# Expert and shared gate/up products moved from fp32 matmuls to split fp32r matmuls, with on-chip buffers re-laid out to hold the high and low halves

A Trainium2 kernel in raw Bass, reviewed for correctness before it was run.

## The reference

~~~python
import numpy as np
import jax
import jax.numpy as jnp
def _softmax(x, axis=-1):
    return jax.nn.softmax(x, axis=axis)
def _gelu(x):
    return jax.nn.gelu(x, approximate=True)
def _silu(x):
    return jax.nn.silu(x)
def _sigmoid(x):
    return jax.nn.sigmoid(x)
def _layernorm(x, axis=-1, eps=1e-05):
    m = jnp.mean(x, axis=axis, keepdims=True)
    v = jnp.var(x, axis=axis, keepdims=True)
    return (x - m) / jnp.sqrt(v + eps)
def _scatter_add(tgt, idx, src, axis=0):
    return tgt.at[idx].add(src)
def _segment_sum(src, seg, n):
    return jax.ops.segment_sum(src, seg, n)
kernel_name = 'mk_prb_d1_jaxref_r8_bfec6f'
def setup_inputs(seed: int=0):
    np.random.seed(seed)
    _w = jnp.asarray
    def _L0_attn_setup():
        import jax, jax.numpy as jnp
        import numpy as np
        HEAD_NUM = 16
        NEG_BIG = 1000000.0
        key = jax.random.key(seed)
        ks = jax.random.split(key, 5)
        E = 128
        B, S = (1, 512)
        x = jax.random.normal(ks[0], (B, S, E), dtype=jnp.float32)
        W1 = jax.random.normal(ks[1], (E, 3 * E), dtype=jnp.float32) * (1.0 / np.sqrt(E))
        b1 = jax.random.normal(ks[2], (3 * E,), dtype=jnp.float32) * 0.02
        Wp = jax.random.normal(ks[3], (E, E), dtype=jnp.float32) * (1.0 / np.sqrt(E))
        bp = jax.random.normal(ks[4], (E,), dtype=jnp.float32) * 0.02
        return {'x': x, 'W1': W1, 'b1': b1, 'Wp': Wp, 'bp': bp}
    _L0_attn_in = _L0_attn_setup()
    def _L0_ffn_setup():
        import jax, jax.numpy as jnp
        import numpy as np
        TOP_K = 2
        def _ffn(x, gw, uw, dw):
            return jax.nn.silu(x @ gw.T) * (x @ uw.T) @ dw.T
        key = jax.random.key(seed)
        ks = jax.random.split(key, 8)
        w = lambda k, shape: jax.random.normal(k, shape, jnp.float32) * 0.02
        return dict(x=jax.random.normal(ks[0], (4, 256, 128), jnp.float32), gate_w=w(ks[1], (8, 128)), expert_gate=w(ks[2], (8, 352, 128)), expert_up=w(ks[3], (8, 352, 128)), expert_down=w(ks[4], (8, 128, 352)), shared_gate=w(ks[5], (352, 128)), shared_up=w(ks[6], (352, 128)), shared_down=w(ks[7], (128, 352)))
    _L0_ffn_in = _L0_ffn_setup()
    _d = {'L0_attn_x': _L0_attn_in['x'], 'L0_attn_W1': _L0_attn_in['W1'], 'L0_attn_b1': _L0_attn_in['b1'], 'L0_attn_Wp': _L0_attn_in['Wp'], 'L0_attn_bp': _L0_attn_in['bp'], 'L0_ffn_gate_w': _L0_ffn_in['gate_w'], 'L0_ffn_expert_gate': _L0_ffn_in['expert_gate'], 'L0_ffn_expert_up': _L0_ffn_in['expert_up'], 'L0_ffn_expert_down': _L0_ffn_in['expert_down'], 'L0_ffn_shared_gate': _L0_ffn_in['shared_gate'], 'L0_ffn_shared_up': _L0_ffn_in['shared_up'], 'L0_ffn_shared_down': _L0_ffn_in['shared_down']}
    _x0 = _d['L0_attn_x']
    _d['L0_attn_x'] = jax.random.normal(jax.random.fold_in(jax.random.key(seed), 1), (8, 512, 128), dtype=_x0.dtype)
    del _x0
    return _d
def reference(L0_attn_x, L0_attn_W1, L0_attn_b1, L0_attn_Wp, L0_attn_bp, L0_ffn_gate_w, L0_ffn_expert_gate, L0_ffn_expert_up, L0_ffn_expert_down, L0_ffn_shared_gate, L0_ffn_shared_up, L0_ffn_shared_down):
    def _L0_attn_ref(x, W1, b1, Wp, bp):
        import jax, jax.numpy as jnp
        import numpy as np
        HEAD_NUM = 16
        NEG_BIG = 1000000.0
        B, S, E = x.shape
        H = HEAD_NUM
        d = E // H
        dk = jnp.asarray(d, x.dtype) ** 0.5
        h = x @ W1 + b1
        h = jnp.swapaxes(h.reshape(B, S, H, 3 * d), 1, 2)
        q, k, v = (h[..., :d], h[..., d:2 * d], h[..., 2 * d:])
        w = jnp.einsum('bhqd,bhkd->bhqk', q, k) / dk
        mask = jnp.tril(jnp.ones((S, S), dtype=x.dtype))
        w = jax.nn.softmax(w * mask - (1.0 - mask) * NEG_BIG, axis=-1)
        a = jnp.einsum('bhqk,bhkd->bhqd', w, v)
        a = jnp.swapaxes(a, 1, 2).reshape(B, S, E)
        return a @ Wp + bp
    def _L0_ffn_ref(x, gate_w, expert_gate, expert_up, expert_down, shared_gate, shared_up, shared_down):
        import jax, jax.numpy as jnp
        import numpy as np
        TOP_K = 2
        def _ffn(x, gw, uw, dw):
            return jax.nn.silu(x @ gw.T) * (x @ uw.T) @ dw.T
        B, S, H = x.shape
        xf = x.reshape(-1, H)
        T = xf.shape[0]
        E = expert_gate.shape[0]
        shared = _ffn(xf, shared_gate, shared_up, shared_down)
        logits = xf @ gate_w.T
        probs = jax.nn.softmax(logits, axis=-1)
        topw, topi = jax.lax.top_k(probs, TOP_K)
        topw = topw / (topw.sum(-1, keepdims=True) + 1e-20)
        comb = jnp.zeros((T, E), xf.dtype).at[jnp.arange(T)[:, None], topi].add(topw)
        def body(acc, ws):
            gw, uw, dw, wcol = ws
            return (acc + _ffn(xf, gw, uw, dw) * wcol[:, None], None)
        routed, _ = jax.lax.scan(body, jnp.zeros_like(xf), (expert_gate, expert_up, expert_down, comb.T))
        return (shared + routed).reshape(B, S, H)
    x = L0_attn_x
    xn = _layernorm(x, axis=-1)
    x = x + _L0_attn_ref(xn, L0_attn_W1, L0_attn_b1, L0_attn_Wp, L0_attn_bp) + _L0_ffn_ref(xn, L0_ffn_gate_w, L0_ffn_expert_gate, L0_ffn_expert_up, L0_ffn_expert_down, L0_ffn_shared_gate, L0_ffn_shared_up, L0_ffn_shared_down)
    return x
_drawn_inputs = setup_inputs
def setup_inputs(seed=0):
    import zlib
    import numpy as np
    out = dict(_drawn_inputs(seed))
    spreads = {}
    factors = {'L0_attn_b1': 17.328,
     'L0_attn_bp': 15.961,
     'L0_ffn_gate_w': 8.0,
     'L0_ffn_expert_gate': 8.0,
     'L0_ffn_expert_up': 8.0,
     'L0_ffn_expert_down': 8.0,
     'L0_ffn_shared_gate': 5.959,
     'L0_ffn_shared_up': 5.908,
     'L0_ffn_shared_down': 5.937}
    for name, (base, spread) in spreads.items():
        noise = np.random.default_rng([zlib.crc32(name.encode()), seed]).standard_normal(out[name].shape)
        drawn = base * np.exp(spread * noise) if base else spread * noise
        out[name] = jnp.asarray(drawn.astype(out[name].dtype))
    for name, factor in factors.items():
        out[name] = (out[name] * factor).astype(out[name].dtype)
    return out
~~~

## The kernel before

This version passed the check below.

Parts that the change does not touch are left out, as marked.

~~~python
from contextlib import ExitStack
import concourse.bass as bass
from concourse import mybir
F32 = mybir.dt.float32
F32R = mybir.dt.float32r
BF16 = mybir.dt.bfloat16
I32 = mybir.dt.int32
U32 = mybir.dt.uint32
ALU = mybir.AluOpType
ACT = mybir.ActivationFunctionType
AX = mybir.AxisListType
P = 128
E = 128
B, S = 8, 512
T = B * S
H = 16
D = E // H
NB = S // P
NT = T // P
HG = 4
NG = H // HG
NX = 8
F = 352
FC = 3
FR = F - 2 * P
NTILE = 2 * T // P + NX
SLOTS = NTILE * P
NPAIR = NTILE // 2
PR = 2 * P
SCALE = float(D) ** -0.5
EPS = 1e-5
NEG = -1.0e30
NU = 11
ST_KB = [0, 0, 0, 0, 1, 1, 1, 1, 2, 2, 3]
ST_HEADS = [[0], [1], [2], [3], [0], [1], [2], [3], [0, 1], [2, 3], [0, 1, 2, 3]]
MX_QB = [0, 1, 1, 2, 2, 2, 2, 3, 3, 3, 3]
MX_HEADS = [[0, 1, 2, 3], [0, 1], [2, 3], [0], [1], [2], [3], [0], [1], [2], [3]]
UB = NG * NU
AHEAD = NU + 6
AV_UNITS = [4, 8, 10, 11]
PRIME_AO, PRIME_T, PRIME_F, PRIME_ATOUT = 2, 2, 1, 1
def attention_moe_kernel(nc, x, w_qkv, b_qkv, w_out, b_out, gate_w, e_gu, e_down, s_gu, s_down, out):
    x_tok = x.rearrange("b s e -> (b s) e")
    out_tok = out.rearrange("b s e -> (b s) e")
    q_rows = nc.dram_tensor("q_rows", [H, 3 * D, S], F32, kind="Internal").ap()
    k_rows = nc.dram_tensor("k_rows", [H, 3 * D, S], F32, kind="Internal").ap()
    sorted_x = nc.dram_tensor("sorted_x", [SLOTS, E], F32, kind="Internal").ap()
    sorted_y = nc.dram_tensor("sorted_y", [SLOTS, E], F32, kind="Internal").ap()
    att_T = nc.dram_tensor("att_T", [B, E, S], F32, kind="Internal").ap()
    with ExitStack() as ctx:
        def sb(name, shape, dt=F32, stack=ctx):
            return stack.enter_context(nc.sbuf_tensor(name, shape, dt))
        def ps(name, shape, stack=ctx):
            return stack.enter_context(nc.psum_tensor(name, shape, F32))
        def sem(name):
            return ctx.enter_context(nc.semaphore(name))
# ... lines 57 to 76 left out
        lg = sb("lg", [P, NT, NX])
        bn = sb("bn", [P, NT, 6])
        mv = sb("mv", [P, NT, 2])
        var = sb("var", [P, NT])
        std = sb("std", [P, NT])
        rstd = sb("rstd", [P, NT])
        newton = sb("newton", [P, NT])
        primed = sb("primed", [P, 6])
        attn = ExitStack()
        q_bd, k_st = [], []
        for i in range(2):
            q_bd.append(sb(f"q_bd{i}", [P, H, S], F32R, attn))
            k_st.append(sb(f"k_st{i}", [P, NG, S], F32R, attn))
        v32 = [sb(f"v32_{i}", [P, NB, H, 32], F32, attn) for i in range(2)]
        q_hi = sb("q_hi", [P, S], F32R, attn)
        q_lo = sb("q_lo", [P, S], F32R, attn)
        k_hi = sb("k_hi", [P, S], F32R, attn)
        k_lo = sb("k_lo", [P, S], F32R, attn)
        vT = sb("vT", [P, S], F32, attn)
        av_sb = [sb(f"av_sb{i}", [P, S], F32, attn) for i in range(2)]
        a_tok = sb("a_tok", [P, NB, E], F32, attn)
        a_T = sb("a_T", [P, S], F32, attn)
        neg_max = sb("neg_max", [P, NG, HG, NB], F32, attn)
        m_row = [sb(f"m_row{g}", [HG * NB, P], F32R, attn) for g in range(NG)]
        one_row = sb("one_row", [1, S], F32, attn)
        inv_sum = sb("inv_sum", [P, NB * HG], F32, attn)
        logit = sb("logit", [P, NT, NX], F32, attn)
        prob = sb("prob", [P, NT, NX], F32, attn)
        cand = sb("cand", [P, NT, NX], F32, attn)
        hot = [sb(f"hot{c}", [P, NT, NX], F32, attn) for c in range(2)]
        hot_bf = sb("hot_bf", [P, NT + 1, NX], BF16, attn)
        rank = sb("rank", [P, NT + 1, NX], F32, attn)
        four = sb("four", [P, NT, NX // 2], F32, attn)
        two = sb("two", [P, NT, NX // 4], F32, attn)
        slot = sb("slot", [P, NT, NX], F32, attn)
        best = [sb(f"best{c}", [P, NT], F32, attn) for c in range(2)]
        pick = sb("pick", [P, NT], F32, attn)
        slot_f = sb("slot_f", [P, 2, NT], F32, attn)
        rows_i = sb("rows_i", [P, NX], I32, attn)
        rows_f = sb("rows_f", [P, NX], F32, attn)
        end_row = sb("end_row", [P, NX], F32, attn)
        base_row = sb("base_row", [P, NX], F32, attn)
        past = sb("past", [1, NTILE, NX], F32, attn)
        tile_f = sb("tile_f", [1, NTILE], F32, attn)
        first = ExitStack()
        x_all = sb("x_all", [P, NT, E], F32, first)
        first.close()
        probs = sb("probs", [P, NU, S], F32, attn)
        attn.close()
        ffn = ExitStack()
        egu = sb("egu", [P, NX, 2, F], F32, ffn)
        edn = sb("edn", [P, NX, FC, E], F32, ffn)
        sb("rest_of_batch_buffers", [P, (H + NG) * S - NX * (2 * F + FC * E)], F32, ffn)
        xg = [sb(f"xg{i}", [P, 2, E], F32, ffn) for i in range(2)]
        xgT = [sb(f"xgT{i}", [P, 2, P], F32, ffn) for i in range(2)]
        sg = sb("sg", [P, 2, F], F32, ffn)
        hid = sb("hid", [P, 2, F], F32, ffn)
        hidT = [sb(f"hidT{i}", [P, FC, 2, P], F32, ffn) for i in range(2)]
        y_sb = [sb(f"y_sb{i}", [P, 2, E], F32, ffn) for i in range(2)]
        s_sig = sb("s_sig", [P, FC, S], F32, ffn)
        s_hid = [sb(f"s_hid{i}", [P, FC, S], F32, ffn) for i in range(2)]
        a_in = [sb(f"a_in{i}", [P, S], F32, ffn) for i in range(2)]
        x_in = [sb(f"x_in{i}", [P, NB, E], F32, ffn) for i in range(2)]
        resT = sb("resT", [P, S], F32, ffn)
        picked = [sb(f"picked{i}", [P, 2, NB, E], F32, ffn) for i in range(2)]
        o_sb = [sb(f"o_sb{i}", [P, NB, E], F32, ffn) for i in range(2)]
        ffn.close()
        bank = [ps(f"bank{i}", [P, S]) for i in range(8)]
        st_bank, mx_bank, av_bank = bank[0:2], bank[2:4], bank[4:6]
        row_bank, proj_bank = bank[6], bank[7]
        x_ld = [sem(f"x_ld{i}") for i in range(4)]
        ones_ld = [sem(f"ones_ld{i}") for i in range(2)]
        w_early, w_late, egu_ld = sem("w_early"), sem("w_late"), sem("egu_ld")
        consts, cleared, ones_set = sem("consts"), sem("cleared"), sem("ones_set")
        fill_done = sem("fill_done")
        stats, std_done = sem("stats"), sem("std_done")
        vec_p, stat1, o_half = sem("vec_p"), sem("stat1"), sem("o_half")
        xn_done, xT_done, xnT_done = sem("xn_done"), sem("xT_done"), sem("xnT_done")
        lg_done, lg_kept = sem("lg_done"), sem("lg_kept")
        vec = sem("vec")
        z_ready, e_ready, hot_ready, count_done, counts_kept, base_ready, routed = (
            sem(n) for n in ("z_ready", "e_ready", "hot_ready", "count_done", "counts_kept", "base_ready", "routed"))
# ... lines 159 to 177 left out
        def half(b, par, n):
            if isinstance(b, int):
                return (b + n) // 2
            return b[1] + (par + n) // 2
        def at(b, par):
            return b if isinstance(b, int) else 2 * b[1] + par
        def shift(t, par, d):
            if isinstance(t, int):
                return t + d, (t + d) % 2
# ... lines 187 to 190 left out
        def _(sp):
            for i in range(4):
# ... lines 193 to 195 left out
                if i == 0:
                    sp.dma_start(gate[:], gate_w).then_inc(w_early, 16)
                    sp.dma_start(wqkv[:], w_qkv).then_inc(w_early, 16)
                    sp.dma_start(bqkv[:], b_qkv).then_inc(w_early, 16)
            def constant_rows(par):
                for g in range(NG):
                    sp.dma_start(k_st[par][P - 1:P, g, :].bitcast(F32), one_row[:]).then_inc(ones_ld[par], 16)
            sp.wait_ge(ones_set, 1)
            sp.wait_ge(cleared, 1)
# ... lines 205 to 212 left out
            def split_rows_in(b, par):
# ... lines 214 to 216 left out
                for j in range(HG):
                    strip = slice(32 * j, 32 * j + 3 * D)
                    sp.dma_start(q_bd[par][strip, j:H:HG, :].bitcast(F32), loads_of(q_rows)[j]).then_inc(qk_ld[par], 16)
                    sp.dma_start(k_st[par][strip, :, :].bitcast(F32), loads_of(k_rows)[j]).then_inc(qk_ld[par], 16)
            def max_row_in(b, par, g):
                n = at(b, par)
                sp.wait_ge(m_ready, sp.snap(NG * n + g + 1))
                sp.dma_start(q_bd[par][P - 1:P, HG * g:HG * (g + 1), :].bitcast(F32), m_row[g][:].bitcast(F32)).then_inc(m_ld[g], 16)
            split_rows_out(0, 0)
            sp.wait_ge(cleared, 2)
# ... lines 227 to 229 left out
            for i in range(2):
                sp.dma_start(sorted_x.rearrange("(p k) e -> p (k e)", p=P)[:, i * half_rows:(i + 1) * half_rows],
                             q_bd[1][:, 0:half_rows // S, :].bitcast(F32).rearrange("p h s -> p (h s)")).then_inc(fill_done, 16)
            sp.wait_ge(qk_ld[0], 16 * 2 * HG)
            max_row_in(0, 0, 0)
            split_rows_out(1, 1)
# ... lines 236 to 238 left out
            for g in range(1, NG - 1):
                max_row_in(0, 0, g)
            sp.dma_start(wout[:], w_out).then_inc(w_late, 16)
            sp.dma_start(bout[:], b_out).then_inc(w_late, 16)
            sp.dma_start(sgu[:], s_gu).then_inc(w_late, 16)
            sp.dma_start(sdn[:, 0:2, :], s_down[0:2 * P, :].rearrange("(c f) e -> f c e", f=P)).then_inc(w_late, 16)
            sp.dma_start(sdn[0:FR, 2, :], s_down[2 * P:F, :]).then_inc(w_late, 16)
            def attention(b, par, more, more2):
                n = at(b, par)
                nxt, _ = shift(b, par, 1)
# ... lines 249 to 252 left out
                if more2:
                    sp.wait_ge(qk_ld[1 - par], sp.snap(16 * 2 * HG * (half(b, par, 1) + 1)))
                    split_rows_out(nxt2, par)
                if more:
# ... lines 257 to 261 left out
                    max_row_in(nxt, 1 - par, 2)
                dst = sp.snap(n * E) if not isinstance(n, int) else n * E
                sp.wait_ge(aT_ready, sp.snap(n + 1 + PRIME_ATOUT))
                sp.dma_start(att_T.rearrange("b e s -> (b e) s")[bass.ds(dst, E), :], a_T[:]).then_inc(aT_st, 16)
            with sp.Fori(0, B // 2 - 1) as i:
                for par in range(2):
                    attention(("r", i), par, True, True)
            attention(B - 2, 0, True, False)
            sp.wait_ge(st_done, UB * (B - 1))
            sp.dma_start(egu[:], e_gu).then_inc(egu_ld, 16)
            for c in range(2):
                sp.dma_start(edn[:, :, c, :], e_down[:, c * P:(c + 1) * P, :].rearrange("x f e -> f x e")).then_inc(egu_ld, 16)
            sp.dma_start(edn[0:FR, :, 2, :], e_down[:, 2 * P:F, :].rearrange("x f e -> f x e")).then_inc(egu_ld, 16)
            attention(B - 1, 1, False, False)
            sp.wait_ge(scattered, 16 * 2 * NT)
            sp.wait_ge(f_done, B + PRIME_F)
            sp.wait_ge(aT_st, 16 * (B + 1))
            def pair_rows(t, n):
                start = sp.snap(n * PR) if not isinstance(n, int) else n * PR
                return t[bass.ds(start, PR), :].rearrange("(k p) e -> p k e", p=P)
            for t in range(2):
                sp.dma_start(xg[t][:], pair_rows(sorted_x, t)).then_inc(xg_ld[t], 16)
# ... lines 284 to 298 left out
            def last_in(b, par):
                n = at(b, par)
                src = n * E if isinstance(n, int) else sp.snap(n * E)
                tok = n * S if isinstance(n, int) else sp.snap(n * S)
                sp.dma_start(a_in[par][:], att_T.rearrange("b e s -> (b e) s")[bass.ds(src, E), :]).then_inc(s_ld[par], 16)
                sp.dma_start(x_in[par][:], x_tok[bass.ds(tok, S), :].rearrange("(n p) e -> p n e", p=P)).then_inc(s_ld[par], 16)
            def last_out(b, par):
                n = at(b, par)
                tok = n * S if isinstance(n, int) else sp.snap(n * S)
                sp.wait_ge(o_sum, sp.snap(n + 1))
                sp.dma_start(out_tok[bass.ds(tok, S), :].rearrange("(n p) e -> p n e", p=P), o_sb[par][:]).then_inc(o_st[par], 16)
            for b in range(2):
                last_in(b, b)
# ... lines 312 to 317 left out
            for par in range(2):
                sp.wait_ge(o_st[par], 16 * (B // 2))
                sp.wait_ge(y_st[par], 16 * (NPAIR // 2))
        @block.gpsimd
        def _(pool):
# ... lines 323 to 330 left out
            ins.then_inc(cleared, 1)
            pool.memset(q_bd[0][:].bitcast(F32), 0.0).then_inc(cleared, 1)
            pool.memset(mask_qk[:], 0.0)
            pool.memset(before[:], 1.0)
# ... lines 335 to 347 left out
            pool.iota(tile_start[:], pattern=[[P, NTILE]], base=0, channel_multiplier=0,
                      allow_small_or_imprecise_dtypes=True).then_inc(consts, 1)
            pool.memset(q_bd[1][:].bitcast(F32), 0.0).then_inc(cleared, 1)
            each = [P, NT, NX]
            chain = [0]
# ... lines 353 to 360 left out
            def mask_block(n, g, kb):
# ... lines 362 to 366 left out
                pool.affine_select(out=diag, in_=diag, compare_op=ALU.is_ge, fill=0.0, base=0,
                                   pattern=[[0, HG // heads], [0, heads], [1, P]], channel_multiplier=-1).then_inc(masked, 1)
            for kb in range(NB):
                mask_block(0, 0, kb)
# ... lines 371 to 376 left out
            def scatter(n):
                for c in range(2):
                    pool.indirect_dma_start(sorted_x, bass.IndirectOffsetOnAxis(ap=slot_idx[:, c, n:n + 1], axis=0),
                                            xn_rows[:, n, :], None).then_inc(scattered, 16)
            pool.wait_ge(routed, 1)
            pool.wait_ge(fill_done, 32)
            for b in range(B):
                for k in range(NG):
                    g = (k + 1) % NG
                    n = b if g else b + 1
                    for kb in range(NB):
                        if n < B:
                            mask_block(n, g, kb)
                        if kb == 1:
                            scatter(b * NB + k)
            for par in range(2):
                pool.wait_ge(y_st[par], 16 * (NPAIR // 2))
            for b in range(B):
                par = b % 2
                if b >= 2:
                    pool.wait_ge(o_sum, b - 1)
                for n in range(NB):
                    for c in range(2):
                        pool.indirect_dma_start(picked[par][:, c, n, :], None, sorted_y,
                                                bass.IndirectOffsetOnAxis(ap=slot_idx[:, c, b * NB + n:b * NB + n + 1], axis=0)
                                                ).then_inc(got[par], 16)
        @block.tensor
        def _(pe):
            def project(n, c, done):
                pe.matmul(proj_bank[:], wqkv[:, c, :], xnT[:, bass.ds(n * S, S)], start=True, stop=True).then_inc(done, 1)
            def v_transposes(n):
                pe.wait_ge(v_biased, n + 1)
# ... lines 409 to 411 left out
            def max_unit(n, par, u):
# ... lines 413 to 426 left out
                diag = dst[:, 0:nh * w].rearrange("p (h w) -> p h w", h=nh)[:, :, qb * P:w]
                pe.matmul(diag, ident_bf[:], mask_qk[:, 0:nh, :], start=False, stop=True, skip_group_check=True).then_inc(mx_done, 1)
            def max_transposes(n, g):
                pe.wait_ge(red_done, n * UB + NU * (g + 1))
                pe.transpose(row_bank[0:HG * NB, 0:P], neg_max[:, g].rearrange("p h n -> p (h n)"), ident[:]).then_inc(m_tr, 1)
            def score_unit(n, par, g, u):
                kb, heads = ST_KB[u], ST_HEADS[u]
# ... lines 434 to 441 left out
            def value_bundle(n, par, g, kb):
# ... lines 443 to 451 left out
                ins.then_inc(av_done, 1)
            def to_tokens(n, g, more):
                pe.wait_ge(av_out, n * NG + g + 1 + PRIME_AO)
                if more or g == 0:
# ... lines 456 to 461 left out
            def to_features(n):
                pe.wait_ge(a_done, (n + 1) * NG)
                for k in range(NB):
                    ins = pe.transpose(row_bank[:, k * P:(k + 1) * P], a_tok[:, k, :], ident[:])
                ins.then_inc(f_done, 1)
            def x_transposes(b):
                pe.wait_ge(xn_done, b + 1)
# ... lines 469 to 549 left out
            pe.wait_ge(ones_ld[1], 16 * NG)
            def attention(b, par, more, more2):
                n = at(b, par)
                for k in range(NG):
                    g = (k + 1) % NG
                    sn, spar = (n, par) if g else (n + 1, 1 - par)
                    for u in range(NU):
# ... lines 557 to 562 left out
                        if more:
                            if k == 0 and u == 0:
                                pe.wait_ge(qk_ld[1 - par], 16 * 2 * HG * (half(b, par, 1) + 1))
                            max_unit(n + 1, 1 - par, k * NU + u)
                        if u == 0:
# ... lines 568 to 597 left out
                for par in range(2):
                    attention(("r", i), par, True, True)
            attention(B - 2, 0, True, False)
            attention(B - 1, 1, False, False)
            g_bank, u_bank = bank[0:2], bank[2:4]
            xgT_bank, hidT_bank, y_bank = bank[4], bank[5:7], bank[7]
            pe.wait_ge(aT_ready, B + PRIME_ATOUT)
            pe.wait_ge(exp_done, B * UB)
            pe.wait_ge(columns_set, 2)
            pe.wait_ge(egu_ld, 16 * 4)
            pe.wait_ge(w_late, 16 * 5)
            def load_columns(step):
                clamped = "DVE clamps the expert before it multiplies"
                _, cols = nc.values_load_multi_w_load_instructions(
                    columns[0:1, bass.ds(step, 1), :].rearrange("o s c -> o (s c)"), engines=[mybir.EngineType.PE], min_val=0,
                    max_val=(NX - 1) * 2 * F, skip_runtime_bounds_check_because=clamped)
                return [c if k < 2 else nc.s_assert_within(c, 0, (NX - 1) * FC * E, skip_runtime_bounds_check_because=clamped)
                        for k, c in enumerate(cols)]
            def x_step(t, par):
                n = at(t, par)
                pe.wait_ge(xg_ld[par], 16 * (half(t, par, 0) + 1))
                for k in range(2):
                    ins = pe.transpose(xgT_bank[:, k * P:(k + 1) * P], xg[par][:, k, :], ident[:])
                ins.then_inc(xg_tr, 1)
            def gate_up(t, par, cols):
                pe.wait_ge(xgT_done, at(t, par) + 1)
                w = egu[:].rearrange("p x a f -> p (x a f)")
                for k in range(2):
                    pe.matmul(g_bank[k][:, 0:F], xgT[par][:, k, :], w[:, bass.ds(cols[k], F)], start=True, stop=True)
                    pe.matmul(u_bank[k][:, 0:F], xgT[par][:, k, :], w[:, bass.ds(cols[k] + F, F)], start=True, stop=True).then_inc(gu_done, 1)
            def down(t, par, cols):
                n = at(t, par)
                pe.wait_ge(hidT_done, n + 1)
                if not (isinstance(n, int) and n == 0):
                    pe.wait_ge(y_out, n)
                w = edn[:].rearrange("p x c e -> p (x c e)")
                for k in range(2):
                    for c in range(FC):
                        m = min(P, F - c * P)
# ... lines 637 to 639 left out
            def hid_transposes(t, par):
                pe.wait_ge(hid_done, 2 * at(t, par) + 2)
                for k in range(2):
                    for c in range(FC):
# ... lines 644 to 646 left out
                ins.then_inc(hid_tr, 1)
            def after_gate_up(t, par, has_next, has_t, has_1):
                if has_next or has_1:
                    cols = load_columns(at(t, par) + 1)
# ... lines 651 to 660 left out
            after_gate_up(0, 0, True, True, False)
            after_gate_up(1, 1, True, True, True)
            with pe.Fori(1, NPAIR // 2 - 1) as i:
                for par in range(2):
                    after_gate_up(("r", i), par, True, True, True)
            for t in range(NPAIR - 2, NPAIR + 1):
                after_gate_up(t, t % 2, t + 1 < NPAIR, t < NPAIR, True)
            res_bank, tok_bank = bank[6], bank[7]
            pe.wait_ge(y_out, NPAIR)
            def shared_up(t, par):
                n = at(t, par)
                for c in range(FC):
                    m = min(P, F - c * P)
                    if not (isinstance(n, int) and n == 0):
                        pe.wait_ge(shid_done, FC * (n - 1) + c + 1)
                    for a in range(2):
                        ins = pe.matmul(bank[2 * c + a][0:m, :], sgu[:, a, c * P:c * P + m], xnT[:, bass.ds(n * S, S)], start=True, stop=True)
                    ins.then_inc(sgu_done, 1)
            def shared_down(t, par):
                n = at(t, par)
                pe.wait_ge(s_ld[par], 32 * (half(t, par, 0) + 1))
                if not (isinstance(n, int) and n == 0):
                    pe.wait_ge(res_out, n)
                pe.matmul(res_bank[:], wout[:], a_in[par][:], start=True, stop=False)
                for c in range(FC):
                    m = min(P, F - c * P)
                    pe.wait_ge(shid_done, FC * n + c + 1)
                    ins = pe.matmul(res_bank[:], sdn[0:m, c, :], s_hid[par][0:m, c, :], start=False, stop=(c == FC - 1))
                ins.then_inc(res_done, 1)
# ... lines 690 to 709 left out
        def _(act):
            def split_high(n, c):
                dst, wr = ((q_hi, q_wr), (k_hi, k_wr))[c]
                act.wait_ge(qk_proj, 2 * n + c + 1)
                if not (isinstance(n, int) and n == 0):
                    act.wait_ge(wr, 48 * n)
                act.activation(dst[:], proj_bank[:], ACT.Identity, bias=bqkv[:, c:c + 1]).then_inc(qk_hi, 1)
            def first_std(i):
                act.wait_ge(stats, i + 1)
                q = slice(i * NT // 4, (i + 1) * NT // 4)
                act.activation(std[:, q], var[:, q], ACT.Sqrt).then_inc(std_done, 1)
            def xT_out(b):
                act.wait_ge(xT_done, b + 1)
                act.activation(xnT[:, b * S:(b + 1) * S], bank[b % 2][:], ACT.Copy).then_inc(xnT_done, 1)
            act.wait_ge(w_early, 48)
            first_std(0)
            xT_out(0)
# ... lines 727 to 737 left out
            act.wait_ge(lg_done, B)
            act.activation(lg[:].rearrange("p n x -> p (n x)"), bank[5][:, 0:NT * NX], ACT.Copy).then_inc(lg_kept, 1)
            act.wait_ge(z_ready, 1)
            act.activation(prob[:], logit[:], ACT.Exp).then_inc(e_ready, 1)
            act.wait_ge(count_done, 1)
            act.activation(rank[:].rearrange("p n x -> p (n x)"), proj_bank[:, 0:(NT + 1) * NX], ACT.Copy).then_inc(counts_kept, 1)
            split_high(1, 0)
            split_high(1, 1)
# ... lines 746 to 752 left out
            def values_out(n, g):
                act.wait_ge(av_done, (n * NG + g + 1) * NB)
                act.wait_ge(t_done, n * NG + g - 1 + PRIME_T)
                act.activation(av_sb[g % 2][:], av_bank[g % 2][:], ACT.Copy).then_inc(av_out, 1)
            def attention(b, par, more, more2):
                n = at(b, par)
                for k in range(NG):
# ... lines 760 to 774 left out
                    attention(("r", i), par, True, True)
            attention(B - 2, 0, True, False)
            attention(B - 1, 1, False, False)
            g_bank, xgT_bank, y_bank = bank[0:2], bank[4], bank[7]
            def x_out(t, par):
                n = at(t, par)
                act.wait_ge(xg_tr, n + 1)
                if not (isinstance(n, int) and n < 2):
                    act.wait_ge(gu_done, 2 * n - 2)
                act.activation(xgT[par][:].rearrange("p k m -> p (k m)"), xgT_bank[:, 0:PR], ACT.Copy).then_inc(xgT_done, 1)
            def sigmoid_part(t, par):
                n = at(t, par)
                for k in range(2):
                    act.wait_ge(gu_done, 2 * n + k + 1)
                    if not (isinstance(n, int) and n < 1):
                        act.wait_ge(hid_done, 2 * n + k - 1)
                    act.activation(sg[:, k, :], g_bank[k][:, 0:F], ACT.Silu).then_inc(sg_done, 1)
            def result(t, par):
                n = at(t, par)
                act.wait_ge(y_done, n + 1)
                if not (isinstance(n, int) and n < 2):
                    act.wait_ge(y_st[par], 16 * half(t, par, 0))
                act.activation(y_sb[par][:].rearrange("p k e -> p (k e)"), y_bank[:, 0:2 * E], ACT.Copy).then_inc(y_out, 1)
            def expert_step(t, par, has_t, has_next, has_1):
                if has_t:
                    sigmoid_part(t, par)
                if has_next:
                    x_out(*shift(t, par, 1))
                if has_1:
                    result(*shift(t, par, -1))
            act.wait_ge(f_done, B + PRIME_F)
            act.wait_ge(aT_st, 16 * (B + 1))
            x_out(0, 0)
            expert_step(0, 0, True, True, False)
# ... lines 809 to 814 left out
            def shared_sigmoid(t, par):
                n = at(t, par)
                for c in range(FC):
                    m = min(P, F - c * P)
                    act.wait_ge(sgu_done, FC * n + c + 1)
                    if not (isinstance(n, int) and n == 0):
                        act.wait_ge(shid_done, FC * (n - 1) + c + 1)
                    act.activation(s_sig[0:m, c, :], bank[2 * c][0:m, :], ACT.Silu).then_inc(ssig_done, 1)
            def result_out(t, par):
                n = at(t, par)
                act.wait_ge(res_done, n + 1)
                if not (isinstance(n, int) and n == 0):
                    act.wait_ge(o_tr, n)
                act.activation(resT[:], bank[6][:], ACT.Identity, bias=bout[:, 0:1]).then_inc(res_out, 1)
            shared_sigmoid(0, 0)
            with act.Fori(0, B // 2 - 1) as i:
# ... lines 831 to 837 left out
        def _(dve):
            chain = [0]
            def link(ins):
                chain[0] += 1
                ins.then_inc(vec, 1)
                dve.wait_ge(vec, chain[0])
            dve.memset(one_row[:], 1.0).then_inc(ones_set, 1)
            link(dve.memset(columns[:], 0))
            for i, (s_, n_) in enumerate(((av_out, PRIME_AO), (t_done, PRIME_T), (f_done, PRIME_F), (aT_ready, PRIME_ATOUT), (aT_st, 16))):
                dve.memset(primed[:, i:i + 1], 0.0).then_inc(s_, n_)
            QT = NT // 4
# ... lines 849 to 853 left out
            def variance(i):
# ... lines 855 to 858 left out
                link(ins)
                dve.tensor_scalar(var[:, q], mv[:, q, 1], EPS, None, ALU.add).then_inc(stats, 1)
            def normal_rows(i):
                q = slice(i * QT, (i + 1) * QT)
# ... lines 863 to 906 left out
            link(dve.tensor_reduce(pick[:], lg[:], AX.X, ALU.max))
            dve.tensor_tensor(logit[:], lg[:], pick[:, :, None].broadcast_to(each), ALU.subtract).then_inc(z_ready, 1)
            dve.wait_ge(consts, 3)
            dve.wait_ge(e_ready, 1)
# ... lines 911 to 936 left out
            def max_rows(n, g):
                dve.wait_ge(m_tr, n * NG + g + 1)
                if not (isinstance(n, int) and n == 0):
                    dve.wait_ge(m_ld[g], 16 * n)
                dve.tensor_copy(m_row[g][:], row_bank[0:HG * NB, 0:P]).then_inc(m_ready, 1)
            def normalise(n, g):
                dve.wait_ge(t_done, n * NG + g + 1 + PRIME_T)
                o = row_bank[:].rearrange("p (n c) -> p n c", c=32)
                dve.reciprocal(inv_sum[:], o[:, :, D]).then_inc(inv_done, 1)
                dve.wait_ge(inv_done, n * NG + g + 1)
                if g == 0:
                    dve.wait_ge(f_done, n + PRIME_F)
                dve.tensor_tensor(a_tok[:, :, g * HG * D:(g + 1) * HG * D].rearrange("p n (h d) -> p n h d", d=D),
                                  row_bank[:].rearrange("p (n h c) -> p n h c", h=HG, c=32)[:, :, :, 0:D],
# ... lines 951 to 969 left out
            link(dve.tensor_copy(rows_f[:], rows_i[:]))
            link(dve.tensor_tensor_scan(end_row[:], ones_f[:], rows_f[:], 0.0, ALU.mult, ALU.add))
            dve.tensor_tensor(base_row[:], end_row[:], rows_f[:], ALU.subtract).then_inc(base_ready, 1)
            tiles = [1, NTILE, NX]
            link(dve.tensor_tensor(past[:], end_row[0:1, None, :].broadcast_to(tiles), tile_start[:, :, None].broadcast_to(tiles), ALU.is_le))
            link(dve.tensor_reduce(tile_f[:], past[:], AX.X, ALU.add))
            pairs = tile_f[:].rearrange("o (p k) -> o p k", k=2)
            dve.tensor_scalar(columns[:, 0:NPAIR, 0:2], pairs, float(NX - 1), float(2 * F), ALU.min, ALU.mult).then_inc(columns_set, 1)
            dve.tensor_scalar(columns[:, 2:NPAIR + 2, 2:4], pairs, float(NX - 1), float(FC * E), ALU.min, ALU.mult).then_inc(columns_set, 1)
            def attention(b, par, more, more2):
                n = at(b, par)
                for k in range(NG):
                    for u in range(NU):
                        s = k * NU + u
                        if more:
                            reduce_unit(n + 1, s)
                        if u == 3 and k == 0:
                            max_rows(n, NG - 1)
                        if u == 3 and k and more:
                            max_rows(n + 1, k - 1)
                        if u == 6:
                            normalise(n, k)
                        if more and s == 4:
                            value_bias(n + 1)
                        if more and s == 8:
                            value_rows(n + 1, 1 - par)
                        if more2 and s == 13:
                            split_low(n + 2, 0)
                        if more2 and s == 18:
                            split_low(n + 2, 1)
                        if u == 9 and k == NG - 1:
                            dve.wait_ge(f_done, n + 1 + PRIME_F)
                            dve.wait_ge(aT_st, 16 * (n + 1))
                            dve.tensor_copy(a_T[:], row_bank[:]).then_inc(aT_ready, 1)
            with dve.Fori(0, B // 2 - 1) as i:
                for par in range(2):
                    attention(("r", i), par, True, True)
            attention(B - 2, 0, True, False)
            attention(B - 1, 1, False, False)
            u_bank, hidT_bank = bank[2:4], bank[5:7]
            def hidden(t, par):
                n = at(t, par)
                if not (isinstance(n, int) and n < 1):
                    dve.wait_ge(hid_tr, n)
                for k in range(2):
                    dve.wait_ge(sg_done, 2 * n + k + 1)
                    dve.tensor_tensor(hid[:, k, :], sg[:, k, :], u_bank[k][:, 0:F], ALU.mult).then_inc(hid_done, 1)
            def hiddenT_out(t, par):
                n = at(t, par)
                dve.wait_ge(hid_tr, n + 1)
                if not (isinstance(n, int) and n < 2):
                    dve.wait_ge(y_done, n - 1)
                dve.tensor_copy(hidT[par][:, 0:2].rearrange("p c k m -> p (c k m)"), hidT_bank[0][:])
                dve.tensor_copy(hidT[par][0:FR, 2].rearrange("p k m -> p (k m)"), hidT_bank[1][0:FR, 0:PR]).then_inc(hidT_done, 1)
            dve.wait_ge(aT_st, 16 * (B + 1))
            for t in range(2):
                hidden(t, t)
                hiddenT_out(t, t)
            with dve.Fori(1, NPAIR // 2) as i:
                for par in range(2):
                    hidden(("r", i), par)
                    hiddenT_out(("r", i), par)
            def shared_hidden(t, par):
                n = at(t, par)
                for c in range(FC):
                    m = min(P, F - c * P)
                    dve.wait_ge(ssig_done, FC * n + c + 1)
                    if c == 0 and not (isinstance(n, int) and n < 2):
                        dve.wait_ge(res_done, n - 1)
                    dve.tensor_tensor(s_hid[par][0:m, c, :], s_sig[0:m, c, :], bank[2 * c + 1][0:m, :], ALU.mult).then_inc(shid_done, 1)
            def add_up(t, par):
                n = at(t, par)
                dve.wait_ge(o_tr, n + 1)
                dve.wait_ge(s_ld[par], 32 * (half(t, par, 0) + 1))
                if not (isinstance(n, int) and n < 2):
                    dve.wait_ge(o_st[par], 16 * half(t, par, 0))
                dve.tensor_tensor(o_sb[par][:], x_in[par][:], bank[7][:].rearrange("p (n e) -> p n e", e=E), ALU.add).then_inc(o_base, 1)
                dve.wait_ge(got[par], 16 * 2 * NB * (half(t, par, 0) + 1))
                dve.wait_ge(o_base, n + 1)
# ... lines 1049 to 1067 left out
_OUTS = [((B, S, E), "float32")]
def kernel(L0_attn_x, L0_attn_W1, L0_attn_b1, L0_attn_Wp, L0_attn_bp, L0_ffn_gate_w, L0_ffn_expert_gate,
# ... lines 1070 to 1085 left out
    for name, a in laid_out.items():
        a = np.ascontiguousarray(a)
        arrays[f"in_{name}"] = a
        args[name] = nc.dram_tensor(f"in_{name}", a.shape, mybir.dt.from_np(a.dtype), kind="ExternalInput").ap()
    (shape, dtype), = _OUTS
    out = nc.dram_tensor("out_0", shape, mybir.dt.from_np(np.dtype(dtype)), kind="ExternalOutput").ap()
# ... lines 1092 to 1095 left out
~~~

## The change

The gate and up projections of the routed and shared experts ran as plain fp32 matmuls. This version splits each operand into an fp32r high part and an fp32r remainder and sums three products, high·high, high·low and low·high, in PSUM. DVE splits the expert weights during the last attention batch, Pool splits `xnT` and the shared weights once attention is over, and ACT and DVE split each gathered pair of token tiles. The even-batch attention buffers are placed first in SBUF, so the expert weights can land there while the last odd batch still runs.

~~~diff
--- before.py
+++ after.py
@@ -82,25 +82,19 @@
         rstd = sb("rstd", [P, NT])
         newton = sb("newton", [P, NT])
         primed = sb("primed", [P, 6])
         attn = ExitStack()
-        q_bd, k_st = [], []
-        for i in range(2):
-            q_bd.append(sb(f"q_bd{i}", [P, H, S], F32R, attn))
-            k_st.append(sb(f"k_st{i}", [P, NG, S], F32R, attn))
-        v32 = [sb(f"v32_{i}", [P, NB, H, 32], F32, attn) for i in range(2)]
+        q_bd, k_st, v32 = [None, None], [None, None], [None, None]
+        def batch_buffers(i):
+            q_bd[i] = sb(f"q_bd{i}", [P, H, S], F32R, attn)
+            k_st[i] = sb(f"k_st{i}", [P, NG, S], F32R, attn)
+            v32[i] = sb(f"v32_{i}", [P, NB, H, 32], F32, attn)
+        batch_buffers(0)
         q_hi = sb("q_hi", [P, S], F32R, attn)
         q_lo = sb("q_lo", [P, S], F32R, attn)
         k_hi = sb("k_hi", [P, S], F32R, attn)
         k_lo = sb("k_lo", [P, S], F32R, attn)
         vT = sb("vT", [P, S], F32, attn)
-        av_sb = [sb(f"av_sb{i}", [P, S], F32, attn) for i in range(2)]
-        a_tok = sb("a_tok", [P, NB, E], F32, attn)
-        a_T = sb("a_T", [P, S], F32, attn)
-        neg_max = sb("neg_max", [P, NG, HG, NB], F32, attn)
-        m_row = [sb(f"m_row{g}", [HG * NB, P], F32R, attn) for g in range(NG)]
-        one_row = sb("one_row", [1, S], F32, attn)
-        inv_sum = sb("inv_sum", [P, NB * HG], F32, attn)
         logit = sb("logit", [P, NT, NX], F32, attn)
         prob = sb("prob", [P, NT, NX], F32, attn)
         cand = sb("cand", [P, NT, NX], F32, attn)
         hot = [sb(f"hot{c}", [P, NT, NX], F32, attn) for c in range(2)]
@@ -117,19 +111,34 @@
         end_row = sb("end_row", [P, NX], F32, attn)
         base_row = sb("base_row", [P, NX], F32, attn)
         past = sb("past", [1, NTILE, NX], F32, attn)
         tile_f = sb("tile_f", [1, NTILE], F32, attn)
+        batch_buffers(1)
+        av_sb = [sb(f"av_sb{i}", [P, S], F32, attn) for i in range(2)]
+        a_tok = sb("a_tok", [P, NB, E], F32, attn)
+        a_T = sb("a_T", [P, S], F32, attn)
+        neg_max = sb("neg_max", [P, NG, HG, NB], F32, attn)
+        m_row = [sb(f"m_row{g}", [HG * NB, P], F32R, attn) for g in range(NG)]
+        one_row = sb("one_row", [1, S], F32, attn)
+        inv_sum = sb("inv_sum", [P, NB * HG], F32, attn)
         first = ExitStack()
         x_all = sb("x_all", [P, NT, E], F32, first)
         first.close()
         probs = sb("probs", [P, NU, S], F32, attn)
         attn.close()
         ffn = ExitStack()
-        egu = sb("egu", [P, NX, 2, F], F32, ffn)
+        egu_lo = sb("egu_lo", [P, NX, 2, F], F32R, ffn)
         edn = sb("edn", [P, NX, FC, E], F32, ffn)
-        sb("rest_of_batch_buffers", [P, (H + NG) * S - NX * (2 * F + FC * E)], F32, ffn)
+        egu_hi = sb("egu_hi", [P, NX, 2, F], F32R, ffn)
+        used, free = NX * (4 * F + FC * E), (H + NG) * S + NB * H * 32 + 5 * S + 5 * NT * NX
+        sb("rest_before_odd_batches", [P, free - used], F32, ffn)
         xg = [sb(f"xg{i}", [P, 2, E], F32, ffn) for i in range(2)]
-        xgT = [sb(f"xgT{i}", [P, 2, P], F32, ffn) for i in range(2)]
+        xgT_hi = [sb(f"xgT_hi{i}", [P, 2, P], F32R, ffn) for i in range(2)]
+        xgT_lo = [sb(f"xgT_lo{i}", [P, 2, P], F32R, ffn) for i in range(2)]
+        xn_hi = sb("xn_hi", [P, T], F32R, ffn)
+        xn_lo = sb("xn_lo", [P, T], F32R, ffn)
+        sgu_hi = sb("sgu_hi", [P, 2, F], F32R, ffn)
+        sgu_lo = sb("sgu_lo", [P, 2, F], F32R, ffn)
         sg = sb("sg", [P, 2, F], F32, ffn)
         hid = sb("hid", [P, 2, F], F32, ffn)
         hidT = [sb(f"hidT{i}", [P, FC, 2, P], F32, ffn) for i in range(2)]
         y_sb = [sb(f"y_sb{i}", [P, 2, E], F32, ffn) for i in range(2)]
@@ -145,9 +154,12 @@
         st_bank, mx_bank, av_bank = bank[0:2], bank[2:4], bank[4:6]
         row_bank, proj_bank = bank[6], bank[7]
         x_ld = [sem(f"x_ld{i}") for i in range(4)]
         ones_ld = [sem(f"ones_ld{i}") for i in range(2)]
-        w_early, w_late, egu_ld = sem("w_early"), sem("w_late"), sem("egu_ld")
+        egu_ld = [sem(f"egu_ld{i}") for i in range(2)]
+        edn_ld, egu_high, egu_split, xg_split, shared_high, shared_split = (
+            sem(n) for n in ("edn_ld", "egu_high", "egu_split", "xg_split", "shared_high", "shared_split"))
+        w_early, w_late = sem("w_early"), sem("w_late")
         consts, cleared, ones_set = sem("consts"), sem("cleared"), sem("ones_set")
         fill_done = sem("fill_done")
         stats, std_done = sem("stats"), sem("std_done")
         vec_p, stat1, o_half = sem("vec_p"), sem("stat1"), sem("o_half")
@@ -267,12 +279,14 @@
                 for par in range(2):
                     attention(("r", i), par, True, True)
             attention(B - 2, 0, True, False)
             sp.wait_ge(st_done, UB * (B - 1))
-            sp.dma_start(egu[:], e_gu).then_inc(egu_ld, 16)
+            for i in range(2):
+                part = slice(i * NX // 2, (i + 1) * NX // 2)
+                sp.dma_start(egu_lo[:, part].bitcast(F32), e_gu[:, part]).then_inc(egu_ld[i], 16)
             for c in range(2):
-                sp.dma_start(edn[:, :, c, :], e_down[:, c * P:(c + 1) * P, :].rearrange("x f e -> f x e")).then_inc(egu_ld, 16)
-            sp.dma_start(edn[0:FR, :, 2, :], e_down[:, 2 * P:F, :].rearrange("x f e -> f x e")).then_inc(egu_ld, 16)
+                sp.dma_start(edn[:, :, c, :], e_down[:, c * P:(c + 1) * P, :].rearrange("x f e -> f x e")).then_inc(edn_ld, 16)
+            sp.dma_start(edn[0:FR, :, 2, :], e_down[:, 2 * P:F, :].rearrange("x f e -> f x e")).then_inc(edn_ld, 16)
             attention(B - 1, 1, False, False)
             sp.wait_ge(scattered, 16 * 2 * NT)
             sp.wait_ge(f_done, B + PRIME_F)
             sp.wait_ge(aT_st, 16 * (B + 1))
@@ -388,8 +402,17 @@
                         if n < B:
                             mask_block(n, g, kb)
                         if kb == 1:
                             scatter(b * NB + k)
+            pool.wait_ge(f_done, B + PRIME_F)
+            pool.wait_ge(aT_st, 16 * (B + 1))
+            pool.wait_ge(w_late, 16 * 5)
+            split = ((xn_hi[:], xn_lo[:], xnT[:]), (sgu_hi[:], sgu_lo[:], sgu[:]))
+            for hi, _, whole in split:
+                pool.tensor_copy(hi, whole).then_inc(shared_high, 1)
+            pool.wait_ge(shared_high, 2)
+            for hi, lo, whole in split:
+                pool.tensor_tensor(lo, whole, hi.bitcast(F32), ALU.subtract).then_inc(shared_split, 1)
             for par in range(2):
                 pool.wait_ge(y_st[par], 16 * (NPAIR // 2))
             for b in range(B):
                 par = b % 2
@@ -603,9 +626,10 @@
             xgT_bank, hidT_bank, y_bank = bank[4], bank[5:7], bank[7]
             pe.wait_ge(aT_ready, B + PRIME_ATOUT)
             pe.wait_ge(exp_done, B * UB)
             pe.wait_ge(columns_set, 2)
-            pe.wait_ge(egu_ld, 16 * 4)
+            pe.wait_ge(egu_split, NX)
+            pe.wait_ge(edn_ld, 16 * FC)
             pe.wait_ge(w_late, 16 * 5)
             def load_columns(step):
                 clamped = "DVE clamps the expert before it multiplies"
                 _, cols = nc.values_load_multi_w_load_instructions(
@@ -619,13 +643,19 @@
                 for k in range(2):
                     ins = pe.transpose(xgT_bank[:, k * P:(k + 1) * P], xg[par][:, k, :], ident[:])
                 ins.then_inc(xg_tr, 1)
             def gate_up(t, par, cols):
-                pe.wait_ge(xgT_done, at(t, par) + 1)
-                w = egu[:].rearrange("p x a f -> p (x a f)")
+                pe.wait_ge(xg_split, at(t, par) + 1)
+                hi, lo = (w[:].rearrange("p x a f -> p (x a f)") for w in (egu_hi, egu_lo))
                 for k in range(2):
-                    pe.matmul(g_bank[k][:, 0:F], xgT[par][:, k, :], w[:, bass.ds(cols[k], F)], start=True, stop=True)
-                    pe.matmul(u_bank[k][:, 0:F], xgT[par][:, k, :], w[:, bass.ds(cols[k] + F, F)], start=True, stop=True).then_inc(gu_done, 1)
+                    g, u = g_bank[k][:, 0:F], u_bank[k][:, 0:F]
+                    gate_cols, up_cols = bass.ds(cols[k], F), bass.ds(cols[k] + F, F)
+                    pe.matmul(g, xgT_hi[par][:, k, :], hi[:, gate_cols], start=True, stop=False)
+                    pe.matmul(g, xgT_hi[par][:, k, :], lo[:, gate_cols], start=False, stop=False)
+                    pe.matmul(u, xgT_hi[par][:, k, :], hi[:, up_cols], start=True, stop=False)
+                    pe.matmul(u, xgT_hi[par][:, k, :], lo[:, up_cols], start=False, stop=False)
+                    pe.matmul(g, xgT_lo[par][:, k, :], hi[:, gate_cols], start=False, stop=True)
+                    pe.matmul(u, xgT_lo[par][:, k, :], hi[:, up_cols], start=False, stop=True).then_inc(gu_done, 1)
             def down(t, par, cols):
                 n = at(t, par)
                 pe.wait_ge(hidT_done, n + 1)
                 if not (isinstance(n, int) and n == 0):
@@ -666,16 +696,21 @@
             for t in range(NPAIR - 2, NPAIR + 1):
                 after_gate_up(t, t % 2, t + 1 < NPAIR, t < NPAIR, True)
             res_bank, tok_bank = bank[6], bank[7]
             pe.wait_ge(y_out, NPAIR)
+            pe.wait_ge(shared_split, 2)
             def shared_up(t, par):
                 n = at(t, par)
                 for c in range(FC):
                     m = min(P, F - c * P)
                     if not (isinstance(n, int) and n == 0):
                         pe.wait_ge(shid_done, FC * (n - 1) + c + 1)
+                    tok = bass.ds(n * S, S)
                     for a in range(2):
-                        ins = pe.matmul(bank[2 * c + a][0:m, :], sgu[:, a, c * P:c * P + m], xnT[:, bass.ds(n * S, S)], start=True, stop=True)
+                        dst, cols = bank[2 * c + a][0:m, :], slice(c * P, c * P + m)
+                        pe.matmul(dst, sgu_hi[:, a, cols], xn_hi[:, tok], start=True, stop=False)
+                        pe.matmul(dst, sgu_hi[:, a, cols], xn_lo[:, tok], start=False, stop=False)
+                        ins = pe.matmul(dst, sgu_lo[:, a, cols], xn_hi[:, tok], start=False, stop=True)
                     ins.then_inc(sgu_done, 1)
             def shared_down(t, par):
                 n = at(t, par)
                 pe.wait_ge(s_ld[par], 32 * (half(t, par, 0) + 1))
@@ -780,9 +815,9 @@
                 n = at(t, par)
                 act.wait_ge(xg_tr, n + 1)
                 if not (isinstance(n, int) and n < 2):
                     act.wait_ge(gu_done, 2 * n - 2)
-                act.activation(xgT[par][:].rearrange("p k m -> p (k m)"), xgT_bank[:, 0:PR], ACT.Copy).then_inc(xgT_done, 1)
+                act.activation(xgT_hi[par][:].rearrange("p k m -> p (k m)"), xgT_bank[:, 0:PR], ACT.Copy).then_inc(xgT_done, 1)
             def sigmoid_part(t, par):
                 n = at(t, par)
                 for k in range(2):
                     act.wait_ge(gu_done, 2 * n + k + 1)
@@ -975,8 +1010,14 @@
             link(dve.tensor_reduce(tile_f[:], past[:], AX.X, ALU.add))
             pairs = tile_f[:].rearrange("o (p k) -> o p k", k=2)
             dve.tensor_scalar(columns[:, 0:NPAIR, 0:2], pairs, float(NX - 1), float(2 * F), ALU.min, ALU.mult).then_inc(columns_set, 1)
             dve.tensor_scalar(columns[:, 2:NPAIR + 2, 2:4], pairs, float(NX - 1), float(FC * E), ALU.min, ALU.mult).then_inc(columns_set, 1)
+            def split_weights(x):
+                if x % (NX // 2) == 0:
+                    dve.wait_ge(egu_ld[x // (NX // 2)], 16)
+                dve.tensor_copy(egu_hi[:, x], egu_lo[:, x].bitcast(F32)).then_inc(egu_high, 1)
+                dve.wait_ge(egu_high, x + 1)
+                dve.tensor_tensor(egu_lo[:, x], egu_lo[:, x].bitcast(F32), egu_hi[:, x].bitcast(F32), ALU.subtract).then_inc(egu_split, 1)
             def attention(b, par, more, more2):
                 n = at(b, par)
                 for k in range(NG):
                     for u in range(NU):
@@ -988,8 +1029,11 @@
                         if u == 3 and k and more:
                             max_rows(n + 1, k - 1)
                         if u == 6:
                             normalise(n, k)
+                        if u == 6 and not more and k:
+                            for x in range(3 * (k - 1), min(3 * k, NX)):
+                                split_weights(x)
                         if more and s == 4:
                             value_bias(n + 1)
                         if more and s == 8:
                             value_rows(n + 1, 1 - par)
@@ -1013,23 +1057,34 @@
                     dve.wait_ge(hid_tr, n)
                 for k in range(2):
                     dve.wait_ge(sg_done, 2 * n + k + 1)
                     dve.tensor_tensor(hid[:, k, :], sg[:, k, :], u_bank[k][:, 0:F], ALU.mult).then_inc(hid_done, 1)
+            def x_low(t, par):
+                n = at(t, par)
+                dve.wait_ge(xgT_done, n + 1)
+                dve.tensor_tensor(xgT_lo[par][:].rearrange("p k m -> p (k m)"), bank[4][:, 0:PR],
+                                  xgT_hi[par][:].bitcast(F32).rearrange("p k m -> p (k m)"), ALU.subtract).then_inc(xg_split, 1)
             def hiddenT_out(t, par):
                 n = at(t, par)
                 dve.wait_ge(hid_tr, n + 1)
                 if not (isinstance(n, int) and n < 2):
                     dve.wait_ge(y_done, n - 1)
                 dve.tensor_copy(hidT[par][:, 0:2].rearrange("p c k m -> p (c k m)"), hidT_bank[0][:])
                 dve.tensor_copy(hidT[par][0:FR, 2].rearrange("p k m -> p (k m)"), hidT_bank[1][0:FR, 0:PR]).then_inc(hidT_done, 1)
             dve.wait_ge(aT_st, 16 * (B + 1))
+            def expert_step(t, par, has_next):
+                hidden(t, par)
+                if has_next:
+                    x_low(*shift(t, par, 1))
+                hiddenT_out(t, par)
+            x_low(0, 0)
             for t in range(2):
-                hidden(t, t)
-                hiddenT_out(t, t)
-            with dve.Fori(1, NPAIR // 2) as i:
+                expert_step(t, t, True)
+            with dve.Fori(1, NPAIR // 2 - 1) as i:
                 for par in range(2):
-                    hidden(("r", i), par)
-                    hiddenT_out(("r", i), par)
+                    expert_step(("r", i), par, True)
+            for t in range(NPAIR - 2, NPAIR):
+                expert_step(t, t % 2, t + 1 < NPAIR)
             def shared_hidden(t, par):
                 n = at(t, par)
                 for c in range(FC):
                     m = min(P, F - c * P)
~~~

## The check

The check is the build for the chip, then a run in the instruction-level simulator with its race detector on. The run must end, and the outputs must be finite and agree with the reference within bounds. The ways it can end:

A. it passes
B. a data race: two accesses to the same memory (SBUF, PSUM or DRAM) that nothing orders, a PSUM bank conflict among them
C. a semaphore race: a wait that different increments can meet, or an increment or clear that is not ordered with a wait and can change what the wait sees
D. deadlock or hang: instructions wait on each other for ever, whether the build finds the cycle, the simulator stops, or the run times out
E. NaN or inf turns up in an output or on the way
F. wrong values: finite, but they differ from the reference by more than the check allows
G. a read of memory that was never written or still holds another tile's data, or an access out of bounds
H. the build refuses the kernel: no space, an operand or instruction that the hardware rules do not allow, or a check of the builder such as low-precision accumulation
I. the chip stops the program with an error

## The review, before the run

**Early overlay (highest risk).** In floats per partition, `q_bd0` is 0–8192, `k_st0` to 10240, `v32_0` to 12288, and `q_hi..k_lo` to 14336.
- `egu_lo` is 0–5632, `edn` to 8704 and `egu_hi` to 14336.
- The DMAs touch only `q_bd0`/`k_st0`. They follow `sp.wait_ge(st_done, UB * (B - 1))`, which covers all scores of batches 0–6, and batch 7 uses the odd buffers.
- DVE writes `egu_hi` only when `not more and k`, so in batch 7 after `normalise(7, k)` with k ≥ 1. The `t_done` wait there follows batch 7's value products on PE, so the reads of `v32_0` for batch 6 are over.
- The split rows of batch 7 left `q_hi..k_lo` by DMA before they were reloaded. PE waited on `qk_ld` for that reload, and those results lead to the same `t_done`. `vT` is not overlaid by any written buffer.

**Weight split counts.** k = 1, 2, 3 give x = 0–2, 3–5, 6–7, so eight splits. x = 0 and x = 4 wait for `egu_ld[0]` and `egu_ld[1]`, one DMA each. `egu_high` orders the copy before the in-place subtract. PE waits for `egu_split` 8 and `edn_ld` 48, which is three DMAs. SP issues the loads before its batch 7 work and needs nothing from DVE's batch 7, so there is no cycle.

**Late overlay.** `xg` starts at 16128, over finished routing scratch. `xn_hi`, `xn_lo`, `sgu_hi` and `sgu_lo` lie at about 17664–27264, mostly over `q_bd1`/`k_st1`. Pool first waits for the final `f_done`, for `aT_st` and for `w_late` 80. `to_features(7)` is the last attention work on PE. The other FFN buffers moved too, but their ACT, DVE and SP writers still hold the end-of-attention waits. `shared_high` 2 separates Pool's copies from its subtracts, and PE waits for `shared_split` 2.

**PSUM bank 4 and `xgT`.** This place deserves the least trust, because a second reader was added and part of the PE step is not shown.
- `x_step` has no wait protecting the bank, so the old code already needed `x_step(t+1)` after `gate_up(t)`.
- `gate_up(t)` now waits for `xg_split` t+1. That follows `xgT_done` t+1, so both the ACT and the DVE reads are over. ACT and DVE do not read the bank together either.
- `xgT_hi[par]` is rewritten after `gu_done` 2n−2, both halves of step n−2. `x_low(n)` inherits that through `xgT_done`, which protects `xgT_lo[par]`.
- `gu_done` sits on the last matmul of each k, and PE completes in program order.

**Deadlock.** DVE runs `hidden(t)`, `x_low(t+1)`, `hiddenT_out(t)`. `x_low(t+1)` needs `x_step(t+1)` and ACT's copy, and neither needs `hiddenT_out(t)`; only `down(t)` does, one step later. The DVE loop covers t = 2–33, then 34 and 35, with no `x_low` after 35. That is 36 `xg_split` increments for 36 gate/up steps.

**Accumulation.** The interleaved `g` and `u` groups sit in different banks (k and 2+k), each opened by one `start=True`. The PSUM page of the Trainium skill makes clearing per bank, so neither erases the other. The shared groups are three consecutive matmuls per bank. M = 96 is consistently sliced.

**Space.** The FFN stack is 40960 floats against about 38884 for attention, so the peak grows by about 8 KiB. The SBUF page of the Trainium skill gives about 208 KiB usable. With the persistent tensors estimated near 45 KiB it fits narrowly; some declarations are hidden.

**Dtypes and numerics.** Both operands of every new product are fp32r. Raw loads use `bitcast(F32)`, and `egu_lo` is rewritten as fp32r before use. ACT and DVE already wrote fp32r tensors; Pool doing so is new. Only low·low is dropped, and routing logits are untouched. All new buffers are fully written before they are read.

Chances: A 80%, B 4%, C 1%, D 2%, E 1%, F 4%, G 1%, H 6%, I 1%.
Forecast: A

## The result

The version passed the check.

## Why

The run ended, the race detector stayed silent and the outputs agreed with the reference. The lines below show why the riskiest places hold.

**Weights loaded while batch 7 runs.** `egu_lo`, `edn` and `egu_hi` take floats 0–5632, 5632–8704 and 8704–14336 of each partition. The new order, `batch_buffers(0)` first and `batch_buffers(1)` after the routing scratch, leaves only even-batch buffers and the four split rows there. With the old order, `q_bd1` would have occupied 10240–18432. `egu_hi` would then have lain over the first eight heads of `q_bd1`, a buffer that batch 7 uses, and the split would have needed an ordering against those reads.

- The DMAs reach only `q_bd0` and `k_st0`, behind `sp.wait_ge(st_done, UB * (B - 1))`, which is 308 score units, all of batches 0 to 6.
- `egu_hi` also covers `v32_0`, whose last reads in batch 6 that wait does not cover. The split runs under `if u == 6 and not more and k:`, so only in batch 7. Its first call follows `normalise(7, 1)`, which waits for `t_done` 28 + 1 + 1 + 2 = 32.
- PE reaches that count after batch 6's value products. A split placed early in batch 6 would have had no such guarantee.

**Splitting the weights in place.** Each copy increments `egu_high`, and `dve.wait_ge(egu_high, x + 1)` precedes the subtract. Without that wait the subtract could read `egu_hi` too early: the VectorE page of the Trainium skill says queue order alone does not make such a read safe.

- The two loads have one semaphore each. On a shared one, a wait for 16 could have been met by parts of both.
- The ranges 0–2, 3–5 and 6–7 give eight increments for `pe.wait_ge(egu_split, NX)`.

**Bank 4 and the token halves.** ACT copies the bank into `xgT_hi`. DVE reads it again only after `dve.wait_ge(xgT_done, n + 1)`, so the two do not read one step's contents together.

- `pe.wait_ge(xg_split, at(t, par) + 1)` puts both reads before the gate/up products. Had it stayed on `xgT_done`, PE could have read `xgT_lo` before it was written.
- That an overwrite of the bank comes after this wait depends on the order inside `after_gate_up`, part of which is left out. The pass is the evidence there.
- `x_low` runs once for step 0 and once in each of steps 0 to 34, which makes 36 increments for 36 steps.

**Pool's split.** Its outputs lie mostly over `q_bd1` and `k_st1`. It first waits for `f_done` at `B + PRIME_F`, and PE signals that count after its last attention work. `pool.wait_ge(shared_high, 2)` separates copies from subtracts, and PE waits for `shared_split` 2.

**Sums.** Each of the three-product groups has one `start=True`. The interleaved `g` and `u` groups use different banks. A second `start=True` on a group's high·low product would have discarded high·high.

**Not settled.** The free SBUF space is not printed, only that the build accepted about 8 KiB more peak. The error size is not shown, so how much each correction product contributes is unknown. No run leaves out a wait, so the slips above are argued from the code (not run).

## On a chip

The simulator's pass does not show that silicon rounds fp32r writes from ACT, DVE and Pool, and fp32r operands in PE, in the way the three-product split needs; nothing shown settles that. Whether the extra products run faster than the fp32 matmuls they replace is also not shown.

## The review in hindsight

The forecast was right. The deciding step was to lay both stacks out in floats and see that `egu_hi` covers `v32_0` and the split rows as well as part of `k_st0`. The review then looked for a separate ordering for those buffers, and found it in `normalise(7, k)` and its `t_done` wait.

The counts it worked out (eight weight splits, 48 for `edn_ld`, 36 for `xg_split`) match the code. Its argument about bank 4 reached as far as the visible lines allow, and it said that part of the PE step was missing.

One weakness is real. For the remaining moved buffers it said that their writers "still hold the end-of-attention waits" and quoted no line. The lines exist: ACT waits for `f_done` and `aT_st`, SP for those two and `scattered`. DVE has `dve.wait_ge(aT_st, 16 * (B + 1))`, and in batch 7 it has already waited for `f_done` at the same count through `dve.wait_ge(f_done, n + 1 + PRIME_F)`.

The space estimate was marked as one, and the build bore out that the buffers fit.

## What to carry to other kernels

When a buffer is laid over another whose user is still running, compute both layouts in numbers and list every old buffer the new one covers. Check the ordering of each, because a wait that frees one, such as the score operands here, may not cover the last reads of its neighbour, such as the value operands. When a PSUM bank gains a second reader, the wait that frees the bank must cover both readers. An in-place split into high and low parts needs a completion wait or an explicit drain between copy and subtract even on one engine.
